# A change to a kernel

A Trainium2 kernel in raw Bass. Each change is traced through the code before it is run; then its result is given, and at the end why.

## The inputs

The reference program's inputs, by name, type and shape:

~~~text
x: float32 [4, 256, 128]
cond_1024: float32 [4, 128]
L0_cond_W_mod: float32 [128, 768]
L0_cond_b_mod: float32 [768]
L0_cond_W_qkv: float32 [128, 3072]
L0_cond_W_out: float32 [1024, 128]
L0_cond_b_out: float32 [128]
L0_cond_W1: float32 [128, 512]
L0_cond_b1: float32 [512]
L0_cond_W2: float32 [512, 128]
L0_cond_b2: float32 [128]
L1_cond_w_norm1: float32 [128]
L1_cond_t1_w1: float32 [128, 128]
L1_cond_t1_b1: float32 [128]
L1_cond_t1_w2: float32 [128, 256]
L1_cond_t1_b2: float32 [256]
L1_cond_w_norm2: float32 [128]
L1_cond_t2_w1: float32 [128, 128]
L1_cond_t2_b1: float32 [128]
L1_cond_t2_w2: float32 [128, 256]
L1_cond_t2_b2: float32 [256]
L1_cond_wq: float32 [128, 128]
L1_cond_bq: float32 [128]
L1_cond_wk: float32 [128, 128]
L1_cond_bk: float32 [128]
L1_cond_wv: float32 [128, 128]
L1_cond_bv: float32 [128]
L1_cond_wo: float32 [128, 128]
L1_cond_bo: float32 [128]
L1_cond_w_gate: float32 [128, 512]
L1_cond_w_up: float32 [128, 512]
L1_cond_w_down: float32 [512, 128]
L2_cond_wi: float32 [128, 128]
L2_cond_ni: float32 [128]
L2_cond_wf: float32 [128, 128]
L2_cond_nf: float32 [128]
L2_cond_wg: float32 [128, 128]
L2_cond_ng: float32 [128]
L2_cond_wo: float32 [128, 128]
L2_cond_no_: float32 [128]
L2_cond_gn: float32 [128]
L2_cond_wm1: float32 [1024, 128]
L2_cond_nm1: float32 [128]
L2_cond_wm2: float32 [128, 512]
L2_cond_nm2: float32 [512]
L2_cond_wa0: float32 [128, 128]
L2_cond_na0: float32 [128]
L2_cond_wa1: float32 [1152, 128]
L2_cond_na1: float32 [128]
L2_cond_wa2: float32 [128, 576]
L2_cond_na2: float32 [576]
L2_cond_wa3: float32 [768, 128]
L2_cond_ba3: float32 [768]
L2_cond_na3: float32 [128]
L2_cond_wr: float32 [768]
L2_cond_wa4: float32 [768, 768]
L2_cond_ba4: float32 [768]
L2_cond_na4: float32 [768]
L3_cond_norm_g: float32 [128]
L3_cond_norm_b: float32 [128]
L3_cond_Wq: float32 [128, 128]
L3_cond_bq: float32 [128]
L3_cond_Wk: float32 [128, 128]
L3_cond_bk: float32 [128]
L3_cond_Wv: float32 [128, 128]
L3_cond_bv: float32 [128]
L3_cond_emb_W: float32 [128, 256]
L3_cond_emb_b: float32 [256]
L3_cond_sn_g: float32 [128]
L3_cond_sn_b: float32 [128]
L3_cond_out_W: float32 [128, 128]
L3_cond_out_b: float32 [128]
~~~

## The kernel

This version passes the check below. Parts that the changes do not touch are left out, as marked.

~~~python
import concourse.bass as bass
import numpy as np
from concourse import mybir
from contextlib import ExitStack
F32 = mybir.dt.float32
BF16 = mybir.dt.bfloat16
F32R = mybir.dt.float32r
ALU = mybir.AluOpType
ACT = mybir.ActivationFunctionType
AX = mybir.AxisListType.X
P = 128
NB, SEQ = 4, 256
QT = SEQ // P
TT_ = NB * QT
TOK = NB * SEQ
H = 16
DH0, DH1 = 64, 8
INNER = H * DH0
FF = 512
ADA = 576
AC = 96
OUT6 = 6 * P
# ... lines 23 to 29 left out
W0, W0N = columns([("mod", 768), ("qkv", 3 * INNER), ("out", INNER), ("w1", FF), ("w2", FF)])
W1, W1N = columns([("t1w1", P), ("t1w2", 2 * P), ("t2w1", P), ("t2w2", 2 * P), ("qkv", 3 * P), ("wo", P),
                   ("gate", FF), ("up", FF), ("down", FF)])
W2, W2N = columns([("wa0", P), ("wa1", 2 * ADA), ("wa3", OUT6), ("wa4", 6 * OUT6), ("wi", P), ("wf", P),
                   ("wg", P), ("wo", P), ("wm1", 2 * FF), ("wm2", FF)])
# ... lines 35 to 37 left out
ROW, ROWN = columns([("gates", 2 * P), ("b_out", P), ("b2", P), ("bqkv1", 3 * P), ("bo1", P), ("ni", P),
                     ("nf", P), ("ng", P), ("no", P), ("gn", P), ("nm1", P), ("nm2", FF), ("bqv3", 2 * P),
                     ("out_b", P), ("cond", NB * P)])
ADR, ADRN = columns([("c", P), ("na0", P), ("na1", P), ("na2", ADA), ("na3", P), ("ba3", OUT6), ("wr", OUT6),
                     ("na4", OUT6), ("ba4", OUT6)])
# ... lines 43 to 48 stand in the diff
    ctx = ExitStack()
    with ctx:
        sems = {}
        def S(name):
            if name not in sems:
                sems[name] = ctx.enter_context(nc.semaphore(name))
            return sems[name]
        def sb(name, shape, dt=F32):
            return ctx.enter_context(nc.sbuf_tensor(name, shape, dt))
        w0s, w1s, w3s = sb("w0s", [P, W0N]), sb("w1s", [P, W1N]), sb("w3s", [P, W3N])
        w2s = sb("w2s", [P, W2N])
        wa2s = sb("wa2s", [AC, 6 * P])
        cols, rows = sb("cols", [P, COLN]), sb("rows", [P, ROWN])
        adrs = sb("adrs", [NB, ADRN])
        TAB, TABN = columns(TABLES)
        tabs = sb("tabs", [P, TABN])
        ident = tabs[:, slice(*TAB["ident"])]
        identb = sb("identb", [P, P], BF16)
        ones = sb("ones", [P, P])
        halves = sb("halves", [P, 8])
        def part(t, at, name, a=0, b=None):
            s, e = at[name]
            return t[:, s + a:(e if b is None else s + b)]
        xs = sb("xs", [P, TT_, P])
        xn = sb("xn", [P, TT_, P])
        tab_ = sb("tab_", [P, 2 * TT_, P])
        ta, tb = tab_[:, 0:TT_, :], tab_[:, TT_:2 * TT_, :]
        xT = sb("xT", [P, TOK])
        big = sb("big", [P, 4 * TOK])
        bns = sb("bns", [P, TT_, 6])
        mv = sb("mv", [P, TT_, 2])
        rstd = sb("rstd", [P, TT_])
        gates = sb("gates", [P, NB, 2, P])
        silu_c = sb("silu_c", [P, NB])
        mod0 = sb("mod0", [P, 6, NB])
        hid1 = sb("hid1", [P, 2, NB])
        ada1 = sb("ada1", [P, 4, NB])
        emb3 = sb("emb3", [P, 2, NB])
        silu_rep = big[:, 0:NB * P].rearrange("p (b d) -> p b d", b=NB)
        def views(area, *named):
            found, n = [], 0
            for shape in named:
                size = int(np.prod(shape))
                v = area[:, n:n + size]
                if len(shape) > 1:
                    names = "abc"[:len(shape)]
                    v = v.rearrange(f"p ({' '.join(names)}) -> p {' '.join(names)}",
                                    **{k: d for k, d in zip(names, shape)})
                found.append(v)
                n += size
            return found
        nmax0, rsum0, rrec0 = sb("nmax0", [P, 4, QT]), sb("rsum0", [P, 4, QT]), sb("rrec0", [P, 4, QT])
# ... lines 101 to 107 stand in the diff
        a4T = sb("a4T", [P, 6, NB], BF16)
        qmx = xn[:, 0, :]
        km = sb("km", [P, NB])
        ks = sb("ks", [P, NB])
        def placed(name, shape, dt=F32):
            return ctx_area.enter_context(nc.sbuf_tensor(name, shape, dt))
# ... lines 114 to 121 left out
        area = sb("area", [P, AREA])
        areab = area[:, :].bitcast(BF16)
        qk, turned = views(area[:, LAYER1_END:], (2, 2 * P), (2 * P,))
        qT, kT, vs, pT = views(area[:, :], (2, 8 * SEQ), (2, 8 * SEQ), (2, QT * INNER), (4, QT * SEQ))
        prob, aT = views(big[:, :], (4, QT * SEQ), (8 * SEQ,))
# ... lines 127 to 130 left out
        par, fT, fTm = views(area[:, :], (NB, OUT6), (TOK,), (TT_, P))
        U_AT = NB * OUT6 + TOK + TT_ * P
        u3, = views(area[:, U_AT:], (2, 3 * 4 * P))
        u3 = u3.rearrange("p h (j t d) -> p h j t d", j=3, t=4)
        hidn, = views(area[:, U_AT:], (TT_, FF))
        JUNK_AT = U_AT + TT_ * FF
        junk, qi, qiT, hq, hqT = views(areab[:, 2 * JUNK_AT:], (2, FF), (3, TT_, P), (3, TOK), (QT, FF), (2, 4, P))
        CTX_AT = JUNK_AT + (2 * FF + 2 * 3 * TOK + QT * FF + 2 * 4 * P) // 2
        ctx3, = views(area[:, CTX_AT:], (NB, P))
        NORMS_AT = CTX_AT + NB * P
# ... lines 141 to 146 stand in the diff
        qka = big[:, :].rearrange("p (s i t d) -> p s i t d", s=2, i=2, t=QT)
        junk1, = views(tb[:, 4:8, :].rearrange("p t d -> p (t d)").bitcast(BF16), (2, FF))
        aT1 = [big[:, 3584:4096], xT[:, 512:1024]]
        a4 = big[0:NB, 0:3 * 2 * ADA].rearrange("p (a n) -> p a n", a=3)
        params = adrs[:, 0:OUT6]
        w2q = w0s[:, :].bitcast(BF16)[:, 0:W2N]
        wa2q = w0s[0:AC, :].bitcast(BF16)[:, W2N:W2N + 6 * P]
        bank = [ctx.enter_context(nc.psum_tensor(f"bank{i}", [P, 512], F32)) for i in range(8)]
        bankb = [b[:, :].bitcast(BF16) for b in bank]
        block = ctx.enter_context(nc.Block())
        def row_bc(r, n):
            return r.unsqueeze(1).to_broadcast([r.shape[0], n, r.shape[1]])
        def two(i):
            return bank[i][:, :].rearrange("p (t d) -> p t d", d=P)
        ADA_NAMES = ["wa0", "wa1", "wa2", "wa3", "wa4"]
        ADA_DEVIATIONS = {"wa0": P, "wa1": P, "wa2": ADA, "wa3": P, "wr": OUT6, "wa4": OUT6}
        DEVIATIONS = {"n1a": (1e-5, P), "n1b": (1e-5, P), "n2a": (1e-6, P), "h2": (1e-8, P), "oo": (1e-5, P),
                      "o2": (1e-8, P), "n2b": (1e-6, P), "m2": (1e-8, P), "hh": (1e-8, FF), "n3": (1e-5, P),
# ... lines 165 to 167 left out
        NORMS = ["n0a", "n0b", "n1a", "n1b", "n3", "n3y"]
        WHOLE = [("wf", 0), ("wf", 1), ("wi", 0), ("wi", 1), ("wg", 0), ("wg", 1), ("wo", 0), ("wo", 1),
                 ("wm1", 0), ("wm1", 1)]
        PLACE = {"wi": 0, "wf": 1, "wg": 2, "wo": 0, "wm1": 0}
# ... lines 172 to 177 left out
        ADA_SHAPE = {"wa0": (1, P, P), "wa1": (1, P, 2 * ADA), "wa2": (6, AC, P), "wa3": (1, P, OUT6),
                     "wa4": (6, P, OUT6)}
        def ada_weight(name, ch, lo, hi):
            if name == "wa2":
                return wa2q[:, ch * P + lo:ch * P + hi]
            width = {"wa0": P, "wa1": 2 * ADA, "wa3": OUT6, "wa4": OUT6}[name]
            return part(w2q, W2, name, ch * width + lo, ch * width + hi)
        def splits(width):
            return [(lo, min(lo + 384, width)) for lo in range(0, width, 384)]
        WEAVE = {"wa0": 2, "wa1": 12, "wa2": 25, "wa3": 35, "wr": 47, "wa4": 49}
# ... lines 188 to 190 left out
        class Core:
            def __init__(self, tag, dh, prob, pT):
                self.tag, self.dh, self.prob, self.pT = tag, dh, prob, pT
        A1 = Core("a1", DH1, prob1, pT1)
# ... lines 195 to 200 stand in the diff
            b, j = i // UNITS, i % UNITS
            if j < 4:
                return "a0_qv", 8 * b + j + 1
            if j < 8:
# ... lines 205 to 220 left out
        SRC = {"wa0": part(adrs, ADR, "c"), "wa1": a4[:, 2, 0:P], "wa2": a4[:, 0, 0:ADA], "wa3": a4[:, 2, 0:P],
               "wr": a4[:, 0, 0:OUT6], "wa4": a4[:, 2, 0:OUT6]}
        DST = {"wa0": a4[:, 2, :], "wa1": a4[:, 2, :], "wa2": a4[:, 2, :], "wa3": a4[:, 0, :], "wa4": params}
# ... lines 224 to 233 left out
        def _(sp):
# ... lines 235 to 237 left out
            sp.dma_start(tabs[:, :], tab).then_inc(S("tab_in"), 16)
            for i in range(3):
                lo, hi = 768 + i * INNER, 768 + (i + 1) * INNER
                sp.dma_start(w0s[:, lo:hi], w0[:, lo:hi]).then_inc(S(("wq0_in", "wk0_in", "wv0_in")[i]), 16)
# ... lines 242 to 245 left out
            sp.dma_start(w2s[:, :], w2).then_inc(S("w2_in"), 16)
            sp.dma_start(wa2s[:, :], wa2).then_inc(S("w2_in"), 16)
            sp.dma_start(adrs[:, :], adr).then_inc(S("adr_in"), 16)
            for half in range(2):
                sp.wait_ge(S("result"), half + 1)
                sp.dma_start(out[half * 512:(half + 1) * 512, :].rearrange("(t p) d -> p t d", p=P),
                             ta[:, half * 4:half * 4 + 4, :]).then_inc(S("out_stored"), 16)
            sp.wait_ge(S("out_stored"), 32)
        @block.gpsimd
        def _(pool):
            pool.memset(halves[:, :], -0.5).then_inc(S("const"), 1)
            pool.memset(ones[:, :], 1.0).then_inc(S("const"), 1)
# ... lines 258 to 267 left out
            def deviation(tag, which=(0, 1)):
                n, (eps, width) = dev_index(tag), DEVIATIONS[tag]
                for half in which:
                    r = dev2[:, n, 4 * half:4 * half + 4]
                    if tag in STATS:
                        pool.wait_ge(S("stats"), nth(STATS, tag, half))
                        pool.tensor_scalar(r, mv[:, 4 * half:4 * half + 4, 1], eps, None, ALU.add
                                           ).then_inc(S("variance"), 1)
                    else:
                        pool.wait_ge(S("squared"), nth(SQUARED, tag, half))
                        pool.tensor_scalar(r, sq[:, n, 4 * half:4 * half + 4], 1.0 / width, eps, ALU.mult,
# ... lines 279 to 285 stand in the diff
                j = QI[name]
                r = AC if name == "wa2" else P
                src = wa2s[:, :] if name == "wa2" else part(w2s, W2, name)
                dst = wa2q[:, :] if name == "wa2" else part(w2q, W2, name)
                src, dst = src[:, lo:hi], dst[:, lo:hi]
                pool.tensor_scalar(src, src, wscale[0:r, j:j + 1], MAGIC, ALU.mult, ALU.add).then_inc(S("wq_step"), 1)
                pool.wait_ge(S("wq_step"), steps[0] + 1)
                pool.tensor_scalar(src, src, MAGIC, 1.0, ALU.subtract, ALU.min).then_inc(S("wq_step"), 1)
                pool.wait_ge(S("wq_step"), steps[0] + 2)
                steps[0] += 2
                return pool.tensor_scalar(dst, src, -1.0, None, ALU.max)
            def weights_of(name, rows_=None):
                if rows_ is None:
                    whole_weights(name).then_inc(S("wq"), 1)
                else:
# ... lines 301 to 309 stand in the diff
                                   ALU.add).then_inc(S("ada_variance"), 1)
                pool.wait_ge(S("ada_variance"), c + 1)
                pool.tensor_tensor(a4s[:, 2:3], a4s[:, 2:3], halves[0:NB, 0:1], ALU.pow).then_inc(S("ada_rstd"), 1)
                for which in BEHIND.get(name, ()):
                    weights_of(*which)
            for name in ("wi", "wf"):
                weights_of(name)
            deviation("n1b")
            for name in ("wg", "wo", "wm1", "wm2"):
                weights_of(name)
            for tag in list(DEVIATIONS)[2:]:
                if tag != "hh":
                    deviation(tag)
                else:
                    for t in range(TT_):
                        pool.wait_ge(S("m2_h"), t + 1)
                        pool.tensor_tensor(hidn[:, t, :], big[:, t * FF:(t + 1) * FF], part(rows, ROW, "nm2"),
                                           ALU.mult).then_inc(S("m2_hn"), 1)
                        if t % 4 == 3:
                            deviation(tag, (t // 4,))
        @block.scalar
        def _(act):
            def acti(o, i, f, **kw):
                return nc.scalar.activation(o, i, f, **kw)
            act.wait_ge(S("col_in"), 16)
            acti(silu_c[:, :], part(cols, COL, "c"), ACT.Silu).then_inc(S("silu_c"), 1)
            def modulated(tag, half, scale, bias, f=ACT.Identity):
                act.wait_ge(S("normed_T"), nth(NORMS, tag, half))
                for b in (2 * half, 2 * half + 1):
                    acti(xT[:, b * SEQ:(b + 1) * SEQ], bank[6 + half][:, (b % 2) * SEQ:(b % 2 + 1) * SEQ],
                         f, scale=scale(b), bias=bias(b)).then_inc(S("xT"), 1)
            def squares(tag, half, src, into):
# ... lines 342 to 344 left out
                for t in half_of(half):
                    m = acti(into[:, half, (t % 4) * P:(t % 4 + 1) * P], src(t), ACT.Square,
                             accum_out=sq[:, n, t:t + 1])
                m.then_inc(S("squared"), 1)
            def core_exp(A, n, slot, half, gslot, hg, g=None):
# ... lines 350 to 353 left out
                for q in range(QT):
                    e = acti(A.prob[:, slot, q, :], bank[half][:, q * SEQ:(q + 1) * SEQ], ACT.Exp,
                             bias=nmax[:, half, q:q + 1], accum_out=rsum[:, gslot, q, hg:hg + 1])
# ... lines 357 to 360 left out
            def take_unit(i):
                b, j = i // UNITS, i % UNITS
                act.wait_ge(S("a0_unit"), i + 1)
                src = bank[unit_bank(i)][:, :]
                if j < 4:
                    acti(qT[:, b % 2, 2 * j:2 * j + 2, :], src.rearrange("p (c q) -> p c q", c=2), ACT.Copy,
                         scale=float(DH0) ** -0.5).then_inc(S("a0_qv"), 1)
                elif j >= 8:
                    u = j - 8
                    acti(vs[:, b % 2, u // 2, u % 2 * 512:(u % 2 + 1) * 512], src, ACT.Copy).then_inc(S("a0_qv"), 1)
            def exponents(n):
# ... lines 372 to 374 left out
                for q in range(QT):
                    e = acti(prob[:, n % 4, q, :], bank[n % 4][:, q * SEQ:(q + 1) * SEQ], ACT.Exp,
                             bias=nmax0[:, n % 4, q:q + 1], accum_out=rsum0[:, n % 4, q:q + 1])
                e.then_inc(S("a0_exp"), 1)
# ... lines 379 to 388 stand in the diff
                    exponents(2 * s)
                for i in units[1:2]:
                    take_unit(i)
                if s < PAIRS:
                    exponents(2 * s + 1)
                for i in units[2:]:
# ... lines 395 to 421 stand in the diff
                act.wait_ge(S("m0_hmm"), u + 1)
                j, half = u % 4, u // 4
                acti(big[:, j * TOK + half * 512:j * TOK + half * 512 + 512], bank[u][:, :], ACT.Gelu,
# ... lines 425 to 439 stand in the diff
                        act.wait_ge(S("a1_part"), 4 * (b - 2) + 2 * (i + 1))
                    acti(hi_of(b, i), x_[:, b * QT:(b + 1) * QT, :].rearrange("p t (h d) -> p (t h) d", d=DH1)
                         .unsqueeze(2).to_broadcast([P, QT * H, 2, DH1]), ACT.Copy).then_inc(S("a1_hi"), 1)
            for b in range(NB + 1):
# ... lines 444 to 446 left out
                if b >= 1:
                    for n in range(4 * (b - 1), 4 * b):
                        act.wait_ge(S("a1_part"), n + 1)
                        acti(part_place(n), bank[6 + n % 2][:, :].rearrange("p (g t) -> p g t", g=2), ACT.Copy
                             ).then_inc(S("a1_taken"), 1)
            act.wait_ge(S("adr_in"), 16)
            acti(SRC["wa0"], SRC["wa0"], ACT.Silu).then_inc(S("silu_row"), 1)
            act.sem_inc(S("a1_exp"), 2)
            def ada_square(name):
                n, width = list(ADA_DEVIATIONS).index(name), ADA_DEVIATIONS[name]
                acti(a4[:, 1, 0:width], SRC[name], ACT.Square, accum_out=a4s[:, 2:3]).then_inc(S("ada_square"), 1)
            def ada_result(name, s):
                act.wait_ge(S("ada_worth"), ADA_NAMES.index(name) + 1)
                lo, hi = splits(ADA_SHAPE[name][2])[s]
                act.wait_ge(S("ada_mm"), ada_pieces(name) + s + 1)
                acti(DST[name][:, lo:hi], bank[7 - s % 2][0:NB, 0:hi - lo], ACT.Copy, scale=a4s[:, 5:6]
                     ).then_inc(S("ada_piece"), 1)
            def weave(i):
                if i == WEAVE["wa2"] - 1:
                    act.wait_ge(S("ada_piece"), ada_pieces("wa2"))
                    acti(a4[:, 0, 0:ADA], a4[:, 2, 0:ADA], ACT.Silu).then_inc(S("silu_row"), 1)
                for name in ADA_NAMES:
                    s = i - WEAVE[name]
                    if s == 0 and name == "wa0":
                        act.wait_ge(S("silu_row"), 1)
                        ada_square(name)
                    if s == 0 and name in ("wa1", "wa3"):
                        act.wait_ge(S("ada_piece"), ada_pieces(name))
                        ada_square(name)
                    if s == 0 and name in ("wa2", "wa4"):
                        act.wait_ge(S("ada_src"), {"wa2": 1, "wa4": 3}[name])
# ... lines 478 to 483 left out
            def take_outputs(half):
                act.wait_ge(S("a1_aTmm"), half + 1)
                acti(aT1[half], bank[6][:, :], ACT.Copy).then_inc(S("a1_aT"), 1)
# ... lines 487 to 489 left out
            for n in range(NH):
# ... lines 491 to 493 left out
                if n + H < NH:
                    dst, src = masked_key(n + H)
                    acti(dst, src, ACT.Copy).then_inc(S("a1_kM"), 1)
                weave(n)
            def take_par(pieces):
                for k in pieces:
                    act.wait_ge(S("par_mm"), k + 1)
                    acti(par[:, k // 2, k % 2 * 384:(k % 2 + 1) * 384], bank[2 + k % 3][:, 0:384], ACT.Copy
# ... lines 502 to 536 left out
            def forgets_T(half):
                act.wait_ge(S("h2_fT"), half + 1)
                acti(fT[:, half * 512:half * 512 + 512], bank[half][:, :], ACT.Copy).then_inc(S("h2_fTs"), 1)
# ... lines 540 to 565 left out
            def hidden_squares(t):
# ... lines 567 to 569 left out
                m = acti(junk[:, t % 2, :], big[:, t * FF:(t + 1) * FF], ACT.Square,
                         accum_out=sq[:, dev_index("hh"), t:t + 1])
# ... lines 572 to 575 left out
            def hidden_turned(t):
                act.wait_ge(S("m2_hqT"), t + 1)
                acti(hqT[:, t % 2, :, :], bankb[t % 2][:, 0:512], ACT.Copy).then_inc(S("m2_hqTs"), 1)
# ... lines 579 to 599 left out
            for b in range(NB):
                act.wait_ge(S("l3_kmax"), b // 2 + 1)
                acti(fT[:, b * SEQ:(b + 1) * SEQ], fT[:, b * SEQ:(b + 1) * SEQ], ACT.Exp, bias=km[:, b:b + 1],
                     accum_out=ks[:, b:b + 1]).then_inc(S("l3_kexp"), 1)
            def exp_queries(half):
                act.wait_ge(S("l3_qsub"), half + 1)
                h4 = slice(4 * half, 4 * half + 4)
                acti(ta[:, h4, :], ta[:, h4, :], ACT.Exp).then_inc(S("l3_qexp"), 1)
            exp_queries(0)
            for half in range(2):
                act.wait_ge(S("l3_kT"), half + 1)
                acti(tb[:, 4 * half:4 * half + 4, :], two(half), ACT.Copy).then_inc(S("l3_kt"), 1)
            exp_queries(1)
            for half in range(2):
                act.wait_ge(S("l3_qT"), half + 1)
                acti(xT[:, half * 512:half * 512 + 512], bank[3 + half][:, :], ACT.Copy).then_inc(S("l3_q"), 1)
                act.wait_ge(S("l3_y"), half + 1)
                acti(ta[:, 4 * half:4 * half + 4, :], two(half), ACT.Copy).then_inc(S("l3_ys"), 1)
# ... lines 618 to 620 left out
        def _(pe):
            mm = nc.tensor.matmul
# ... lines 623 to 668 left out
            def unit(i):
# ... lines 670 to 685 left out
                else:
                    pe.wait_ge(S("wv0_in"), 16)
                    u = j - 8
                    m = mm(to[:, :], xT[:, b * SEQ + u // 2 * P:b * SEQ + (u // 2 + 1) * P],
# ... lines 690 to 692 left out
            def pair_scores(p):
# ... lines 694 to 698 left out
                for q in range(QT):
                    for a in range(2):
                        r = slice(a * DH0, (a + 1) * DH0)
                        m = mm(bank[(2 * p + a) % 4][:, q * SEQ:(q + 1) * SEQ], qT[r, b % 2, c, q * P:(q + 1) * P],
# ... lines 703 to 716 left out
            def pair_values(p):
# ... lines 718 to 722 left out
                for k in range(QT):
                    for a in range(2):
                        n = 2 * p + a
                        m = mm(bank[6][a * DH0:(a + 1) * DH0, 0:SEQ], vs[:, b % 2, k, (2 * c + a) * DH0:(2 * c + a + 1) * DH0],
                               pT[:, n % 4, k, :], start=(k == 0), stop=(k == QT - 1))
                m.then_inc(S("a0_PV"), 1)
            def result(b):
# ... lines 730 to 735 left out
                for q in range(QT):
                    for c in range(8):
                        m = mm(bank[7][:, q * P:(q + 1) * P], aT[:, c, q * P:(q + 1) * P],
                               part(w0s, W0, "out", c * P, (c + 1) * P), start=(c == 0), stop=(c == 7))
                m.then_inc(S("a0_ymm"), 1)
            for i in range(8):
                unit(i)
            for s in range(PAIRS + 3):
# ... lines 744 to 753 left out
                    turn0(2 * s - 1)
                for i in units[2:]:
                    unit(i)
                if s % 8 == 2 and s > 8:
# ... lines 758 to 763 stand in the diff
                       start=True, stop=True)
            m.then_inc(S("t_mm"), 1)
            pe.wait_ge(S("hid1"), 2)
            for i in range(2):
                for half in range(2):
                    m = mm(bank[4][:, 8 * i + 4 * half:8 * i + 4 * half + 4],
                           part(w1s, W1, ("t1w2", "t2w2")[i], half * P, (half + 1) * P), hid1[:, i, :],
                           start=True, stop=True)
            pe.wait_ge(S("w3_in"), 16)
            for half in range(2):
                m = mm(bank[4][:, 16 + 4 * half:20 + 4 * half], part(w3s, W3, "emb", half * P, (half + 1) * P),
# ... lines 775 to 779 left out
            def down_half(tag, w, at, name, half, to, ready):
                pe.wait_ge(S(ready[0]), ready[1])
                for t in half_of(half):
                    for j in range(4):
                        m = mm(two(to)[:, t % 4, :], big[:, j * TOK + t * P:j * TOK + (t + 1) * P],
                               part(w, at, name, j * P, (j + 1) * P), start=(j == 0), stop=(j == 3))
                m.then_inc(S(tag), 1)
            for u in range(8):
# ... lines 788 to 791 left out
                m = mm(bank[u][:, :], part(w0s, W0, "w1", j * P, (j + 1) * P), xT[:, half * 512:half * 512 + 512],
# ... lines 793 to 799 left out
            normed_T("n1a", 0)
            for t in range(TT_):
# ... lines 802 to 804 left out
                    pe.wait_ge(S("x_ready"), 2)
                if t >= 6:
                    pe.wait_ge(S("a1_qkv"), t - 5)
                mm(bank[(t + 2) % 6][:, 0:3 * P], xT[:, t * P:(t + 1) * P], part(w1s, W1, "qkv"), start=True,
                   stop=True).then_inc(S("a1_qkvmm"), 1)
# ... lines 810 to 817 stand in the diff
                if n >= 2:
                    pe.wait_ge(S("a1_taken"), n - 1)
                for g in range(2):
                    for t in range(QT):
                        m = nc.tensor.transpose(bank[6 + n % 2][:, g * SEQ + t * P:g * SEQ + (t + 1) * P],
# ... lines 823 to 825 left out
            pe.wait_ge(S("wscale"), 1)
# ... lines 827 to 833 left out
            def ada_product(name, s):
                n, r, width = ADA_SHAPE[name]
                pe.wait_ge(S("ada_qTs"), ADA_NAMES.index(name) + 1)
                pe.wait_ge(S("wq"), QI[name] + 1)
                lo, hi = splits(width)[s]
                if s == 2:
                    pe.wait_ge(S("ada_piece"), ada_pieces(name) + 1)
                for ch in range(n):
                    m = mm(bank[7 - s % 2][0:NB, 0:hi - lo], a4T[0:r, ch, :], ada_weight(name, ch, lo, hi),
# ... lines 843 to 856 left out
            def outputs(half):
                pe.wait_ge(S("a1_aT"), half + 1)
                for t in half_of(half):
                    m = mm(two(7 - 2 * half)[:, t % 4, :], aT1[half][:, (t % 4) * P:(t % 4 + 1) * P], part(w1s, W1, "wo"),
                           start=True, stop=True)
                m.then_inc(S("a1_ymm"), 1)
            for i in range(NH + 3):
# ... lines 864 to 878 left out
                if i == OUT_STEP:
                    pe.wait_ge(S("ada_piece"), ada_pieces("wa4") + 2)
# ... lines 881 to 883 left out
            def par_products(pieces):
                for k in pieces:
# ... lines 886 to 888 left out
                    mm(bank[2 + k % 3][:, 0:384], part(tabs, TAB, "sel", b * P, (b + 1) * P)[0:NB, :],
# ... lines 890 to 934 left out
            pe.wait_ge(S("wq"), len(QUANT))
            def half_T(done, src, half, to):
                for t in half_of(half):
                    m = nc.tensor.transpose(two(to)[:, t % 4, :], src(t), ident)
                m.then_inc(S(done), 1)
# ... lines 940 to 1030 left out
        def _(dve):
            V = nc.vector
            chain = [0]
            def link(ins):
                chain[0] = chain[0] + 1
                ins.then_inc(S("dve_step"), 1)
                dve.wait_ge(S("dve_step"), chain[0])
            def tt(o, a, b, op=ALU.mult):
                return V.tensor_tensor(o, a, b, op)
            def ts(o, a, s1, s2, op0, op1=ALU.bypass):
                return V.tensor_scalar(o, a, s1, s2, op0, op1) if s2 is not None else V.tensor_scalar(o, a, s1, None, op0)
# ... lines 1042 to 1051 left out
            def wait_dev(tag, half):
                dve.wait_ge(S("deviation"), nth(DEVIATIONS, tag, half))
# ... lines 1054 to 1113 left out
            def residual(half, src, at, j, ready, n):
# ... lines 1115 to 1120 left out
                tt(xs[:, h4, :], xs[:, h4, :], ta[:, h4, :], ALU.add).then_inc(S("x_ready"), 1)
            V.memset(wsum[:, :], 0.0).then_inc(S("wsum_zero"), 1)
# ... lines 1123 to 1131 left out
            ts(rstd[:, :], mv[:, :, 1], 1e-5, None, ALU.add).then_inc(S("n0a_stats"), 1)
# ... lines 1133 to 1142 left out
            ts(mod0[:, 1:5:3, :], mod0[:, 1:5:3, :], 1.0, None, ALU.add).then_inc(S("mod0"), 1)
# ... lines 1144 to 1159 left out
            def normalise(A, g, n, gslot, dst):
                dve.wait_ge(S(A.tag + "_PV"), n + 3)
                V.reciprocal(rrec[:, :, :], rsum[:, gslot, :, :]).then_inc(S(A.tag + "_rrec"), 1)
# ... lines 1163 to 1184 left out
            def worth0(p):
                dve.wait_ge(S("a0_exp"), 2 * p + 2)
                at = 2 * p % 4
                V.reciprocal(rrec0[:, at:at + 2, :], rsum0[:, at:at + 2, :]).then_inc(S("a0_rec"), 1)
                dve.wait_ge(S("a0_rec"), p + 1)
                for n in (2 * p, 2 * p + 1):
                    for q in range(QT):
                        m = ts(prob[:, n % 4, q, :], prob[:, n % 4, q, :], rrec0[:, n % 4, q:q + 1], None, ALU.mult)
                    m.then_inc(S("a0_nrm"), 1)
            def batch_out(b):
                dve.wait_ge(S("a0_ymm"), b + 1)
# ... lines 1196 to 1198 left out
                link(tt(yb[:, :, :], yb[:, :, :], row_bc(gates[:, b, 0, :], QT)))
                xb = xs[:, b * QT:(b + 1) * QT, :]
                link(tt(xb, xb, yb[:, :, :], ALU.add))
                for q in range(QT):
                    m = V.bn_stats(bns[:, q, :], xs[:, b * QT + q, :])
                link(m)
                for q in range(QT):
                    m = V.bn_aggr(mv[:, q, :], bns[:, q, :])
                link(m)
                ts(rstd[:, 0:QT], mv[:, 0:QT, 1], 1e-5, None, ALU.add).then_inc(S("a0_variance"), 1)
            def batch_normed(b):
                dve.wait_ge(S("a0_rstd"), b + 1)
                for q in range(QT):
                    t = b * QT + q
                    m = ts(xn[:, t, :], xs[:, t, :], mv[:, q, 0:1], rstd[:, q:q + 1], ALU.subtract, ALU.mult)
# ... lines 1214 to 1234 left out
                if s % 8 == 2 and s > 8:
                    batch_out(s // 8 - 1)
                if s % 8 == 3 and s > 8:
                    batch_normed(s // 8 - 1)
# ... lines 1239 to 1244 stand in the diff
            link(tt(ada1[:, 2:4, :], bank[4][:, 8:16].rearrange("p (j b) -> p j b", b=NB),
                    part(cols, COL, "t2b2").unsqueeze(2).to_broadcast([P, 2, NB]), ALU.add))
            for i, w in ((0, "wn1"), (2, "wn2")):
                link(ts(ada1[:, i, :], ada1[:, i, :], 1.0, part(cols, COL, w), ALU.add, ALU.mult))
            link(tt(emb3[:, :, :], bank[4][:, 16:24].rearrange("p (j b) -> p j b", b=NB),
                    part(cols, COL, "embb").unsqueeze(2).to_broadcast([P, 2, NB]), ALU.add))
            link(ts(emb3[:, 0, :], emb3[:, 0, :], 1.0, None, ALU.add))
            link(V.scalar_tensor_tensor(emb3[:, 1, :], emb3[:, 0, :], part(cols, COL, "snb"), emb3[:, 1, :],
                                        ALU.mult, ALU.add))
            ts(emb3[:, 0, :], emb3[:, 0, :], part(cols, COL, "sng"), None, ALU.mult).then_inc(S("ada_cols"), 1)
            def mlp_out(half):
                dve.wait_ge(S("m0_ymm"), half + 1)
                h4 = slice(4 * half, 4 * half + 4)
                link(tt(ta[:, h4, :], two(half), row_bc(part(rows, ROW, "b2"), 4), ALU.add))
                for b in (2 * half, 2 * half + 1):
                    m = tt(ta[:, 2 * b:2 * b + 2, :], ta[:, 2 * b:2 * b + 2, :], row_bc(gates[:, b, 1, :], QT))
                link(m)
                tt(xs[:, h4, :], xs[:, h4, :], ta[:, h4, :], ALU.add).then_inc(S("x_ready"), 1)
            mlp_out(0)
            rms_norm("n1a", 0)
# ... lines 1265 to 1267 left out
            def roped(t, lo=0, hi=DH1):
                return tab_.rearrange("p (i t) (h d) -> p t i h d", i=2, d=DH1)[:, t, :, :, lo:hi]
            def table(t, name, lo, hi):
                return part(tabs, TAB, name, t % QT * 2 * DH1, (t % QT + 1) * 2 * DH1)\
                    .rearrange("p (i d) -> p i d", i=2)[:, :, lo:hi].unsqueeze(2).to_broadcast([P, 2, H, hi - lo])
            def heads(v, lo, hi):
                return v.rearrange("p (i h d) -> p i h d", i=2, d=DH1)[:, :, :, lo:hi]
            def low_parts(b):
                for i, x_ in enumerate((ta, tb)):
# ... lines 1277 to 1280 left out
            for t in range(TT_):
# ... lines 1282 to 1289 left out
                tt(heads(turned, 0, 4), heads(qk[:, t % 2, :], 4, 8), table(t, "sin", 0, 4))
                link(tt(heads(turned, 4, 8), heads(qk[:, t % 2, :], 0, 4), table(t, "sin", 4, 8)))
                tt(roped(t), roped(t), heads(turned, 0, 8), ALU.add).then_inc(S("a1_rope"), 1)
                if t % QT == 1 and t > QT:
                    low_parts(t // QT - 1)
# ... lines 1295 to 1304 stand in the diff
                dst, src = masked_key(n)
                V.tensor_copy(dst, src).then_inc(S("a1_kM0"), 1)
            for n in range(3):
                first_key(n)
            def row_factors(name):
                link(ts(a4s[:, 3:4], a4s[:, 3:4], 1e-5, None, ALU.max))
                link(V.reciprocal(a4s[:, 4:5], a4s[:, 3:4]))
                ts(a4s[:, 4:5], a4s[:, 4:5], 127.0, None, ALU.mult)
                ts(a4s[:, 5:6], a4s[:, 3:4], 1.0 / 127.0, wclip[0:NB, QI[name]:QI[name] + 1], ALU.mult, ALU.mult
                   ).then_inc(S("ada_worth"), 1)
            def weave(i):
                for n, name in enumerate(ADA_NAMES):
# ... lines 1317 to 1320 left out
                    if s == 0 and name == "wa2":
                        dve.wait_ge(S("silu_row"), 2)
                        tt(a4[:, 0, 0:ADA], a4[:, 0, 0:ADA], a4[:, 2, ADA:2 * ADA]).then_inc(S("ada_src"), 1)
                    if s == USE:
                        if name == "wa2":
# ... lines 1326 to 1336 left out
                    if s == SCALE:
                        dve.wait_ge(S("ada_worth"), n + 1)
                        ts(row, row, a4s[:, 4:5], MAGIC, ALU.mult, ALU.add).then_inc(S("ada_row"), 1)
                    if s == CLIP:
                        dve.wait_ge(S("ada_row"), 3 * n + 2)
                        ts(row, row, MAGIC + 127.0, MAGIC - 128.0, ALU.min, ALU.max).then_inc(S("ada_row"), 1)
                    if s == TAKE:
                        dve.wait_ge(S("ada_qT"), n + 1)
                        ts(a4T[0:r, 0:chs, :], bank[6][0:r, 0:4 * chs].rearrange("p (c b) -> p c b", b=NB), MAGIC, None,
                           ALU.subtract).then_inc(S("ada_qTs"), 1)
                    if s == RESULT + 2 and name == "wa3":
                        dve.wait_ge(S("ada_piece"), ada_pieces("wa4"))
                        tt(SRC["wr"], SRC["wr"], part(adrs, ADR, "ba3"), ALU.add).then_inc(S("ada_src"), 1)
                    if s == RESULT + 2 and name == "wa4":
                        dve.wait_ge(S("ada_piece"), ada_pieces("wa4") + 2)
                        link(tt(params, params, part(adrs, ADR, "ba4"), ALU.add))
                        for j in (1, 4):
                            m = ts(params[:, j * P:(j + 1) * P], params[:, j * P:(j + 1) * P], 1.0, None, ALU.add)
                        m.then_inc(S("par_rows"), 1)
                if i == WEAVE["wr"] + USE:
                    dve.wait_ge(S("ada_rstd"), 5)
                    V.scalar_tensor_tensor(SRC["wa4"], SRC["wr"], a4s[:, 2:3], part(adrs, ADR, "wr"), ALU.mult,
                                           ALU.mult).then_inc(S("ada_src"), 1)
                    dve.wait_ge(S("ada_src"), 3)
            def attention_out(half):
                dve.wait_ge(S("a1_ymm"), half + 1)
                h4 = slice(4 * half, 4 * half + 4)
                link(tt(xn[:, h4, :], two(7 - 2 * half), row_bc(part(rows, ROW, "bo1"), 4), ALU.add))
# ... lines 1365 to 1473 left out
            def hidden_whole(t):
# ... lines 1475 to 1484 left out
                ts(hq[:, t % 2, :], o, MAGIC, MAGIC, ALU.add, ALU.subtract).then_inc(S("m2_hq"), 1)
# ... lines 1486 to 1523 left out
            for half in range(2):
                hs = heads_of(half)
                for t in half_of(half):
                    dve.wait_ge(S("l3_qv"), t // 2 * 2 + 2)
                    src = bank[2 + t // 2][:, (t % 2) * 2 * P:(t % 2 + 1) * 2 * P]
# ... lines 1529 to 1552 left out
            for half in range(2):
# ... lines 1554 to 1557 left out
                tt(ta[:, h4, :], ta[:, h4, :], xs[:, h4, :], ALU.add).then_inc(S("result"), 1)
# ... lines 1559 to 1569 left out
        both = np.stack([v * scale, v], axis=1)
        both = both.reshape(QT, P, 2 * DH1).transpose(1, 0, 2).reshape(P, -1)
# ... lines 1572 to 1581 left out
def kernel(**inputs):
# ... lines 1583 to 1593 left out
    wa2 = L(2, "wa2").T.reshape(6, AC, P).transpose(1, 0, 2).reshape(AC, -1)
# ... lines 1595 to 1616 left out
~~~

## The check

Each version is built for the chip and then run in the instruction-level simulator with its race detector on. The run must end, and the outputs must be finite and agree with the reference within bounds. A version can fail by a data race, a semaphore race, a deadlock, NaN or inf, wrong values, a read of memory that it has not written, or a refusal by the build. The simulator fills memory that was never written with NaN and refuses most reads of bytes that still belong to an earlier tile.

## Change 1, to the kernel above

~~~diff
--- before.py
+++ after.py
@@ -43,6 +43,9 @@
 QUANT = [("wa0", P * P), ("wa1", 2 * ADA * P), ("wa2", ADA * P), ("wa3", OUT6 * P), ("wa4", OUT6 * OUT6),
          ("wi", P * P), ("wf", P * P), ("wg", P * P), ("wo", P * P), ("wm1", 2 * FF * P), ("wm2", FF * P)]
 QI = {name: n for n, (name, _) in enumerate(QUANT)}
+SUMS = [("wa0", 0, P), ("wa1", 0, 768), ("wa1", 768, 2 * ADA), ("wa2", 0, 6 * P), ("wa3", 0, OUT6)]
+SUMS += [("wa4", i * OUT6, (i + 1) * OUT6) for i in range(6)]
+SUMS += [("wi", 0, P), ("wf", 0, P), ("wg", 0, P), ("wo", 0, P), ("wm1", 0, 2 * FF), ("wm2", 0, FF)]
 TABLES = [("cos", QT * 2 * DH1), ("sin", QT * 2 * DH1), ("ident", P), ("blocks", P),
           ("sel", NB * P), ("inv_n", 11)]
 def cond_seq_kernel(nc, x, w0, w1, w2, wa2, w3, col, row, adr, tab, out):
@@ -101,7 +104,7 @@
         nmax = sb("nmax", [P, 2, QT])
         rsum = sb("rsum", [P, 2, QT, 4])
         rrec = sb("rrec", [P, QT, 4])
-        wsum = sb("wsum", [P, len(QUANT)])
+        wsum = sb("wsum", [P, len(SUMS)])
         wclip = sb("wclip", [P, len(QUANT)])
         wscale = sb("wscale", [P, len(QUANT)])
         a4s = sb("a4s", [NB, 8])
@@ -141,6 +144,7 @@
         dev2, sq, top2, am2, qs = views(area[:, NORMS_AT:], (11, TT_), (11, TT_), (2, 12), (2, 12), (2, 12))
         top2, am2, qs = (v.rearrange("p h (j t) -> p h j t", j=3) for v in (top2, am2, qs))
         yb = tb[:, 4:4 + QT, :]
+        absolute, = views(ta[:, :, :].rearrange("p t d -> p (t d)").bitcast(BF16), (2 * FF,))
         att1 = xn
         pT1 = xT[:, :].rearrange("p (s k q) -> p s k q", s=2, k=QT)
         prob1 = tab_[:, 0:12, :].rearrange("p (s q a) d -> p s q (a d)", s=3, q=QT)
@@ -195,6 +199,7 @@
         PAIRS = NB * H // 2
         UNITS = 12
         UNIT_STEP = [(0, 1), (2, 3), (), (4, 5), (6, 7), (8, 9), (10,), (11,)]
+        SUM_STEP = 9
         def unit_bank(i):
             return 4 + i % 4 if i < 8 else 7
         def unit_taken(i):
@@ -279,7 +284,6 @@
                                            ALU.add).then_inc(S("variance"), 1)
                     pool.wait_ge(S("variance"), nth(DEVIATIONS, tag, half))
                     pool.tensor_tensor(r, r, halves[:, 0:4], ALU.pow).then_inc(S("deviation"), 1)
-            deviation("n1a")
             pool.wait_ge(S("wscale"), 1)
             steps = [0]
             def whole_weights(name, lo=0, hi=None):
@@ -301,9 +305,13 @@
                     w = whole_weights(name, rows_ * OUT6, (rows_ + 1) * OUT6)
                     if rows_ == 5:
                         w.then_inc(S("wq"), 1)
-            BEHIND = {"wa0": [("wa1",), ("wa2",)], "wa1": [("wa3",), ("wa4", 0), ("wa4", 1)],
+            BEHIND = {"wa1": [("wa3",), ("wa4", 0), ("wa4", 1)],
                       "wa2": [("wa4", 2), ("wa4", 3)], "wa3": [("wa4", 4), ("wa4", 5)]}
             weights_of("wa0")
+            weights_of("wa1")
+            deviation("n1a", (0,))
+            weights_of("wa2")
+            deviation("n1a", (1,))
             for c, (name, width) in enumerate(ADA_DEVIATIONS.items()):
                 pool.wait_ge(S("ada_square"), c + 1)
                 pool.tensor_scalar(a4s[:, 2:3], a4s[:, 2:3], 1.0 / width, 1e-6 if name == "wr" else 1e-8, ALU.mult,
@@ -379,10 +387,22 @@
             def take_outputs0(p):
                 act.wait_ge(S("a0_PV"), p + 1)
                 acti(aT[:, p % 8, :], bank[6][:, 0:SEQ], ACT.Copy).then_inc(S("a0_aT"), 1)
+            def weight_sum(n):
+                name, lo, hi = SUMS[n]
+                r = AC if name == "wa2" else P
+                w = wa2s[:, lo:hi] if name == "wa2" else part(w2s, W2, name, lo, hi)
+                if n == 0:
+                    act.wait_ge(S("w2_in"), 32)
+                    act.wait_ge(S("wsum_zero"), 1)
+                else:
+                    act.wait_ge(S("wsum"), n)
+                acti(absolute[0:r, 0:hi - lo], w, ACT.Abs, accum_out=wsum[0:r, n:n + 1]).then_inc(S("wsum"), 1)
             for u in range(4):
                 take_unit(u)
             for s in range(PAIRS + 2):
                 units = step_units(s)
+                if 0 <= s - SUM_STEP < len(SUMS):
+                    weight_sum(s - SUM_STEP)
                 for i in units[0:1]:
                     take_unit(i)
                 if s < PAIRS:
@@ -395,27 +415,10 @@
                     take_unit(i)
                 if s >= 2:
                     take_outputs0(s - 2)
-            def weight_sums(names, into):
-                for name in names:
-                    j = QI[name]
-                    r = AC if name == "wa2" else P
-                    src = wa2s[:, :] if name == "wa2" else part(w2s, W2, name)
-                    done = wsums[0]
-                    if done:
-                        act.wait_ge(S("wsum"), done)
-                    acti(into[0:r, 0:src.shape[1]], src, ACT.Abs, accum_out=wsum[0:r, j:j + 1]).then_inc(S("wsum"), 1)
-                    wsums[0] += 1
-            wsums = [0]
-            act.wait_ge(S("w2_in"), 32)
-            act.wait_ge(S("wsum_zero"), 1)
-            act.wait_ge(S("a0_ymm"), NB)
-            weight_sums(("wa4",), big[:, :].bitcast(BF16))
             act.wait_ge(S("t_mm"), 1)
             for i in range(2):
                 acti(hid1[:, i, :], bank[3][:, 4 * i:4 * i + 4], ACT.Silu,
                      bias=part(cols, COL, ("t1b1", "t2b1")[i])).then_inc(S("hid1"), 1)
-            weight_sums(("wa1", "wa3"), big[:, :].bitcast(BF16))
-            act.wait_ge(S("wsum"), wsums[0])
             for half in range(2):
                 modulated("n0b", half, lambda b: mod0[:, 4, b:b + 1], lambda b: mod0[:, 3, b:b + 1])
             for u in range(8):
@@ -425,15 +428,11 @@
                      bias=part(cols, COL, "b1", j, j + 1)).then_inc(S("m0_h"), 1)
             act.wait_ge(S("x_ready"), 1)
             squares("n1a", 0, lambda t: xs[:, t, :], junk1)
-            weight_sums(("wa0", "wi", "wf"), areab)
             act.wait_ge(S("ada_cols"), 1)
             modulated("n1a", 0, lambda b: ada1[:, 0, b:b + 1], lambda b: ada1[:, 1, b:b + 1])
-            weight_sums(("wg",), areab)
             act.wait_ge(S("x_ready"), 2)
             squares("n1a", 1, lambda t: xs[:, t, :], junk1)
-            weight_sums(("wo", "wm2", "wa2", "wm1"), areab)
             modulated("n1a", 1, lambda b: ada1[:, 0, b:b + 1], lambda b: ada1[:, 1, b:b + 1])
-            act.wait_ge(S("wsum"), len(QUANT))
             def high_parts(b):
                 for i, x_ in enumerate((ta, tb)):
                     if b >= 2:
@@ -758,6 +757,12 @@
                     result(s // 8 - 1)
                 if 2 <= s < PAIRS + 2:
                     pair_values(s - 2)
+            pe.wait_ge(S("wsum"), len(SUMS))
+            for n, (name, lo, hi) in enumerate(SUMS):
+                j = QI[name]
+                m = mm(bank[3][:, 8 + j:9 + j], ones[:, :], wsum[:, n:n + 1], start=(lo == 0),
+                       stop=(n + 1 == len(SUMS) or SUMS[n + 1][0] != name))
+            m.then_inc(S("wsum_mm"), 1)
             pe.wait_ge(S("w1_in"), 16)
             for i in range(2):
                 m = mm(bank[3][:, 4 * i:4 * i + 4], part(w1s, W1, ("t1w1", "t2w1")[i]), part(cols, COL, "c"),
@@ -810,8 +815,6 @@
                 if t == 3:
                     normed_T("n1a", 1)
             pe.wait_ge(S("a1_qkv"), 3)
-            pe.wait_ge(S("wsum"), len(QUANT))
-            mm(bank[4][:, 0:len(QUANT)], ones[:, :], wsum[:, :], start=True, stop=True).then_inc(S("wsum_mm"), 1)
             for n in range(4 * NB):
                 b, i, c = n // 4, n // 2 % 2, n % 2
                 pe.wait_ge(S("a1_lo"), 2 * b + i + 1)
@@ -1239,6 +1242,12 @@
             batch_normed(NB - 1)
             dve.wait_ge(S("a0_normed"), NB)
             dve.sem_inc(S("normed"), 2)
+            dve.wait_ge(S("wsum_mm"), 1)
+            dve.wait_ge(S("t_mm"), 1)
+            dve.wait_ge(S("hid1"), 2)
+            link(tt(wclip[:, :], bank[3][:, 8:8 + len(QUANT)], part(tabs, TAB, "inv_n")))
+            link(ts(wclip[:, :], wclip[:, :], 1e-5, None, ALU.max))
+            V.reciprocal(wscale[:, :], wclip[:, :]).then_inc(S("wscale"), 1)
             dve.wait_ge(S("cond_mm"), 1)
             link(tt(ada1[:, 0:2, :], bank[4][:, 0:8].rearrange("p (j b) -> p j b", b=NB),
                     part(cols, COL, "t1b2").unsqueeze(2).to_broadcast([P, 2, NB]), ALU.add))
@@ -1295,10 +1304,6 @@
                 if t == 1:
                     rms_norm("n1a", 1)
             low_parts(NB - 1)
-            dve.wait_ge(S("wsum_mm"), 1)
-            link(tt(wclip[:, :], bank[4][:, 0:len(QUANT)], part(tabs, TAB, "inv_n")))
-            link(ts(wclip[:, :], wclip[:, :], 1e-5, None, ALU.max))
-            V.reciprocal(wscale[:, :], wclip[:, :]).then_inc(S("wscale"), 1)
             dve.wait_ge(S("a1_taken"), 4 * NB)
             dve.wait_ge(S("kaM_zero"), 2)
             def first_key(n):
~~~

### Trace

1. Hunks in order.
- `SUMS`: list of (name, lo, hi) column ranges.
- `wsum` widens from 11 to `len(SUMS)` columns.
- `absolute`: bf16 view over `ta`, 1024 elements.
- `SUM_STEP = 9`.
- Pool: `deviation("n1a")` leaves its place before the `wscale` wait; its halves now follow `wa1` and `wa2`; `BEHIND["wa0"]` goes.
- ACT: `weight_sum(n)` enters the layer 0 loop; all `weight_sums` calls and their waits go.
- PE: 17 small matmuls into bank 3 columns 8 to 18 after the pair loop; the bank 4 product goes.
- DVE: the `wclip`/`wscale` computation moves before the `cond_mm` wait and reads bank 3.

2. Counts. `SUMS` holds 5 + 6 + 6 = 17 entries. The ACT loop runs s = 0..33, so `weight_sum` runs for s = 9 (n = 0) through s = 25 (n = 16). A middle trip, s = 14, gives n = 5: `wa4`, columns 0 to 768. All 17 increments of `wsum` occur, and `pe.wait_ge(S("wsum"), len(SUMS))` asks for 17. Ranges: `wa1` 0..768 and 768..1152 cover 2*ADA = 1152; `wa4` covers 6*768; `wa2` covers 768 columns on 96 rows. The widest output is 2*FF = 1024, the size of `absolute`. Growth of `wsum` is 24 bytes per partition.

3. Is every `wsum` byte written before the matmul reads it? For n = 3 (`wa2`) only rows 0..95 are written. `V.memset(wsum[:, :], 0.0)` covers the rest, and n = 0 waits `wsum_zero` 1 as well as `w2_in` 32, both DMAs. Later entries wait `wsum` n, so they also stand behind those waits, and two successive writes of `absolute` are ordered.

4. Does `absolute` collide with live data? It is `ta[:, 0:4, :]`. In this phase `yb = tb[:, 4:6]`, while `prob` and `aT` lie in `big`. The next printed writer of `ta` is `mlp_out(0)`, behind `m0_ymm`; PE produces that after waiting for all 17 sums. Lines 1054 to 1113 and 1123 to 1131, where an earlier use could stand, are left out; no other printed layer 0 line before `mlp_out` uses `ta`.

5. Accumulation flags in bank 3. n = 0 starts column 8 and stops. n = 1 starts column 9; n = 2 has lo = 768, so start is false and it adds to column 9. n = 5 starts column 12 and n = 6..10 add to it; n = 10 stops because the next name is `wi`. The Trainium skill's PSUM page says a starting matmul clears the bits of the whole bank, not the data. No group remains open across another's start, so sums survive. The later `t1w1` products with `start=True` touch columns 0..7 and leave the data at 8..18.

6. Was bank 3 free when PE writes it? Score 63 used bank 63 % 4 = 3; its exponent reads that bank. `turn0(2 * s - 1)` at s = 32 handles 63 and depends on the normalised probabilities, hence on `a0_exp`; its own wait is in lines left out. `pair_values(31)` at s = 33 follows. The old `t_mm` products wrote the same bank at the same spot.

7. DVE read of bank 3. `wsum_mm` 1 and `t_mm` 1 finish the PE writes, and `hid1` 2 finishes both ACT reads of columns 0..7. So no second engine is in the bank when the read begins. The `tt` has one PSUM input and one SBUF input, which is legal, and each `link` waits for its own step before the dependent operation.

8. Next writer of bank 3 after that read: `for u in range(8)` at u = 3, `mm(bank[u][:, :], ...)`. What orders it behind the DVE read? PE's printed waits are `hid1` 2 and `w3_in`. The `normed` count used by the turning is raised by `dve.sem_inc(S("normed"), 2)` before the DVE read, so it does not order the pair. ACT's `modulated("n0b", ...)` waits `normed_T`, nothing later of DVE. A wait on `ada_cols`, raised after the bank 3 read in DVE order and behind its `link`, would order it.

9. Bank 4 has a comparable reader: DVE reads it up to `emb3` before `ada_cols`, and u = 4 overwrites it, so some PE wait of that kind must exist no later than u = 4. Whether it stands before u = 3 or only at u = 4 is in lines 775 to 779 and 788 to 791, which are left out. This place stays open; the printed lines neither show the order nor show its absence.

10. Early Pool start: `wscale` now comes before the layer 0 MLP, and Pool writes `w2q`, `wa2q` over `w0s`. W2N = 128 + 1152 + 768 + 4608 + 512 + 1024 + 512 = 8704 bf16, or 4352 fp32 columns; `wa2q` ends at bf16 9472, fp32 4736. In `w0s`, `mod` ends at 768, `qkv` at 3840, `out` at 4864, and `w1` begins at 4864. So `w1` and `w2`, still needed, are untouched. The `out` columns are last read by `result(3)` at s = 34, and DVE waited `a0_ymm` 4 in `batch_out(3)` before `wscale`. The `qkv` reads precede that.

11. In-place changes of `w2s` by Pool: all sums read it before `wsum` 17, hence before `wscale`.

12. Pool counts. The order of `wq` stays wa0, wa1, wa2, wa3, wa4: `QI[name] + 1` still matches. `deviation` keeps half 0 then half 1 of n1a, then n1b. Can it hang? Half 0 needs `squared` from ACT, which needs `x_ready` 1, with no Pool weight involved. Half 1 needs `x_ready` 2. Pool's weight work before each needs only `wscale`, raised earlier by DVE. No cycle.

13. DVE cycle: it waits `wsum_mm`, which PE raises after its loop; PE's loop needs no DVE step beyond `batch_normed(3)`, and `hid1` follows `t_mm`. It ends.

14. New early reads. `ones` on PE comes before the old place; its memset precedes Pool's `halves` powers in layer 0, though the `const` waits (258 to 267) are left out. `inv_n` arrives under `tab_in`, which also brings `ident`, used by the layer 0 turns on which DVE has waited; the explicit waits are left out.

15. Removed ACT waits. `a0_ymm` NB protected `big` against the scratch; the Gelu writes of `big` still wait `m0_hmm`, behind `result(3)` on PE. The final `wsum` wait guarded `areab`, no longer scratch. On PE, the bank 4 product is gone with its read, and `a1_qkv` 3 remains.

16. Weighing: counts, placement, flags and the overlay in `w0s` close. The open risk is a race on bank 3 at u = 3, which an earlier-than-needed PE wait would close and no printed line settles. The riskiest new access with a printed close is the DVE read of bank 3, closed at its beginning by `dve.wait_ge(S("hid1"), 2)`. The forecast is a pass, with a data race as the main alternative.

Verdict before the run: it passes the check (chance of passing: 60 in 100).

### Result

The version failed with a data race.

~~~text
PsumBankConflict: PSUM bank conflict (core 0): PE WRITE(bank3) and the earlier DVE READ(bank3) both use PSUM bank 3, partitions 0-31, and nothing orders them: the earlier instruction is DVE instruction #377 and engine PE is only synchronized with DVE instructions through #376.
Prior Instruction I-5014 : DVE TensorTensor wait:S[hid1]>=2 out=[dt.float32@wclip_set:[[11, 128], [1, 11]]] in=[dt.float32@bank3_set+8:[[512, 128], [1, 11]], dt.float32@tabs_set+832:[[843, 128], [1, 11]]] op=AluOpType.mult  update:S[dve_step]++1
Current Instruction I-2678 :  PE Matmult wait:S[xT]>=6 out=[dt.float32@bank3_set:[[512, 128], [1, 512]]] in=[dt.float32@xT_set:[[1024, 128], [1, 512]], dt.float32@w0s_set+5248:[[5888, 128], [1, 128]]] start_tensor_calc=True stop_tensor_calc=True tile_size=(128, 128) tile_position=(0, 0)  update:S[m0_hmm]++1
~~~

## Trying a fix

Step 8 found this fault. Instruction #377 is the DVE `tt` into `wclip`, and PE knows DVE only through #376. The PE write is u = 3: `w0s_set+5248` is `w1` at 4864 plus 3 * P. PE needs a completion behind that read; `wscale` 1 supplies it, needing nothing from the MLP.

~~~diff
--- before.py
+++ after.py
@@ -783,4 +783,5 @@
             normed_T("n0b", 0)
             normed_T("n0b", 1)
+            pe.wait_ge(S("wscale"), 1)
             def down_half(tag, w, at, name, half, to, ready):
                 pe.wait_ge(S(ready[0]), ready[1])
~~~

`wscale` rises with the reciprocal, behind two `link` waits and so behind the completed bank 3 read; PE then writes bank 3 at u = 3. No deadlock is seen: DVE needs only `wsum_mm`, `t_mm` and `hid1` 2, all reached before the new wait. The semaphore rises once, so its count is exact. The remaining risk is a later fault that this one hid, in the early Pool weights or the scratch over `ta`; the trace closes both on printed lines. Chance of passing: 86 in 100.

The patched version passed the check.

The run confirms that `wscale` 1 orders the bank 3 read before the u = 3 write. The patch cures the fault, though nothing was run on a chip. Placed before the loop, the wait also holds back u = 0 to 2, which use other banks and do not need it. The forecast's "the trace closes both on printed lines" is false for the scratch: step 4 says of an earlier use of `ta` that the lines where it could stand "are left out".

## Why change 1 failed

Two engines in one PSUM bank and the same partitions need an order, whatever columns they touch. The message names the bank and the partitions, and the Trainium skill's PSUM page gives this rule by bank and quadrant. Before the change the only readers of bank 3 in this stretch were ACT's for `hid1`, and `pe.wait_ge(S("hid1"), 2)` closed them. The change added DVE's read for `wclip`, and PE waits for nothing that DVE raises after that read before it writes the bank at u = 3.

On a chip (not run), an overlap would raise `PSUM_COLLISION` with wrong reads, or the sums would be overwritten before the read.

The trace in hindsight. Steps 8 and 9 reached the exact pair and then left it open, and step 16 forecast a pass. Step 8 had already shown that `normed`, `hid1` and `normed_T` do not cover the read. Step 9 then allowed that a wait needed for bank 4 might stand early enough for bank 3.

The printed kernel argued against that. Before the change bank 3 needed no PE wait on DVE before u = 3, and the change added none. Apart from `dve_step`, on which the printed code makes only DVE wait, the first DVE releases after the read are `wscale` and `ada_cols`, and PE's printed wait on `wscale` comes far later. With no printed line giving the order, the forecast belonged on the race.

Step 7 claims too much when it says that no second engine is in the bank when the read begins, and step 16 repeats it with "closed at its beginning". The waits on `wsum_mm`, `t_mm` and `hid1` finish only the earlier accesses; nothing in the failing version keeps PE's u = 3 write from starting before the read does.

To carry over. When a change gives a PSUM bank a reader on another engine, find the semaphore which that engine raises with the read, with a later compute instruction, or behind its own wait for the read or an explicit drain after it, and which the bank's next writer waits on, directly or through a chain of waits on other engines. An increment raised before the read, or a third engine's semaphore that both wait on, does not order them.
